# A change to a kernel

A Trainium2 kernel in raw Bass. Each change is traced through the code before it is run; then its result is given, and at the end why.

## The inputs

From the reference program:

~~~python
kernel_name = 'mk_flamingo_gated_d1_seqx_r4_69a3da'
~~~

The reference program's inputs, by name, type and shape:

~~~text
x: float32 [8, 256, 1024]
ctx_4096: float32 [8, 256, 1024]
g_xattn: float32 [1]
g_ffn: float32 [1]
L0_xattn_Wt: float32 [256, 256]
L0_xattn_Wp: float32 [256, 256]
L0_xattn_Wg: float32 [256, 256]
L0_xattn_Wz: float32 [256, 32]
L0_xattn_gn_w: float32 [256]
L0_xattn_gn_b: float32 [256]
L0_ffn_A_w: float32 [512, 1024]
L0_ffn_B_w: float32 [1024, 512]
L0_ffn_Wq_w: float32 [16, 1024]
L0_ffn_keys: float32 [64, 16]
~~~

## The kernel

This version passes the check below. Parts that the changes do not touch are left out, as marked.

~~~python
import concourse.bass as bass
from concourse import mybir
from contextlib import ExitStack
import math
def flamingo_block(nc, x, ctx, xT, cT, wt, wzT, wpT, wg, aT, bT, wq, keysT, norms, out):
    f32 = mybir.dt.float32
    f32r = mybir.dt.float32r
    ALU = mybir.AluOpType
    ACT = mybir.ActivationFunctionType
    NB, T, P, D = x.shape
    C = T * P
    HALF = 512
    NH = D // HALF
    GROUP = 32
    GPT = P // GROUP
    NN = aT.shape[2]
    RD, NE = keysT.shape
    RANK = NN // NE
    KD = D // P
    KN = NN // P
    KH = KD // 2
    ZC = NN + NE
    ZH = ZC // 2
    E0 = ZH // RANK
    E1 = NE - E0
    EPS = 1e-5
    FFN_SCALE = 32 / 16
    TAKEN = -3.0e38
    USES = T * NH
    N_LOTS = KD + KN * NH
    SLOTS = 4
    with ExitStack() as stack:
        def sb(name, shape, dt=f32):
            return stack.enter_context(nc.sbuf_tensor(name, shape, dt))
        def sem(name):
            return stack.enter_context(nc.semaphore(name))
        def sems(name, n):
            return [sem(f"{name}{i}") for i in range(n)]
        A_hi, A_lo = sb("A_hi", [P, KD, ZC], f32r), sb("A_lo", [P, KD, ZC], f32r)
        B_hi, B_lo = sb("B_hi", [P, KN, D], f32r), sb("B_lo", [P, KN, D], f32r)
        Wp_hi, Wp_lo = sb("Wp_hi", [P, T, C], f32r), sb("Wp_lo", [P, T, C], f32r)
        Wu_hi, Wu_lo = sb("Wu_hi", [P, T, C], f32r), sb("Wu_lo", [P, T, C], f32r)
        Wg_sb = sb("Wg_sb", [P, T, C])
        x_sb, c_sb, raw = sb("x_sb", [P, T, D]), sb("c_sb", [P, T, D]), sb("raw", [P, KD, C])
        c_hi, c_lo = sb("c_hi", [P, T, D], f32r), sb("c_lo", [P, T, D], f32r)
        xT_hi, xT_lo = sb("xT_hi", [P, KD, C], f32r), sb("xT_lo", [P, KD, C], f32r)
        cT_hi, cT_lo = sb("cT_hi", [P, KD, C], f32r), sb("cT_lo", [P, KD, C], f32r)
        uw = [sb(f"uw{i}", [P, T, D]) for i in range(2)]
        hT_hi, hT_lo = sb("hT_hi", [P, T, KD * P], f32r), sb("hT_lo", [P, T, KD * P], f32r)
        zg_sb = sb("zg_sb", [P, NN])
        zT_hi, zT_lo = sb("zT_hi", [P, T, KN * P], f32r), sb("zT_lo", [P, T, KN * P], f32r)
        M_hi, M_lo = sb("M_hi", [P, T, C], f32r), sb("M_lo", [P, T, C], f32r)
        cb_sb, products = sb("cb_sb", [P, C]), sb("products", [P, T, C])
        ident, group_mean = sb("ident", [P, P]), sb("group_mean", [P, P])
        minus_half, eps = sb("minus_half", [P, T]), sb("eps", [P, T])
        norms_sb, tg, tg2, ntg = sb("norms_sb", [P, 2 + 2 * T]), sb("tg", [P, 2]), sb("tg2", [P, 1]), sb("ntg", [P, 1])
        gnw_t, gnb_t = sb("gnw_t", [P, T]), sb("gnb_t", [P, T])
        x_st, x_mv = sb("x_st", [P, T, NH * 6]), sb("x_mv", [P, T, 2])
        x_ve, x_rs, neg_x = sb("x_ve", [P, T]), sb("x_rs", [P, T]), sb("neg_x", [P, T])
        c_sum, beta = sb("c_sum", [P, T]), sb("beta", [P, T])
        u_st, u_mv, neg_u = sb("u_st", [P, T, NH * 6]), sb("u_mv", [P, T, 2]), sb("neg_u", [P, T])
        w_sq, w_ve, w_rs = sb("w_sq", [P, T]), sb("w_ve", [P, T]), sb("w_rs", [P, T])
        g_mean, u_dev = sb("g_mean", [P, T]), sb("u_dev", [P, T])
        att_var, va = sb("att_var", [P, 2 * T]), sb("va", [P, 2 * T])
        att, a2 = sb("att", [P, T]), sb("a2", [P, T])
        y_ve, y_rs = sb("y_ve", [P, T]), sb("y_rs", [P, T])
        slope, kappa, kappa0 = sb("slope", [P, T]), sb("kappa", [P, T]), sb("kappa0", [P, T])
        sc, sc1, sc2 = sb("sc", [P, NE]), sb("sc1", [P, NE]), sb("sc2", [P, NE])
        top_a, top_b, neg_max = sb("top_a", [P, 8]), sb("top_b", [P, 8]), sb("neg_max", [P, 1])
        ex, eg = sb("ex", [P, NE]), sb("eg", [P, NE])
        g_sum, g_rec, g_scale = sb("g_sum", [P, 1]), sb("g_rec", [P, 1]), sb("g_scale", [P, 1])
        flat0, flat1 = (uw[i][:, :, :].rearrange("p t d -> p (t d)") for i in range(2))
        wt_nat = flat0[:, 0:HALF].rearrange("p (t c) -> p t c", t=T)
        wz_sb = flat0[:, HALF:HALF + T * P].rearrange("p (t o) -> p t o", t=T)
        wq_sb = flat0[0:RD, D - C:2 * D - C]
        keys_sb = flat0[0:RD, 2 * D - C:2 * D - C + NE]
        wp_nat = zg_sb[:, :].rearrange("p (t c) -> p t c", t=T)
        def slot(j):
            return flat1[:, (j % SLOTS) * HALF:(j % SLOTS + 1) * HALF]
# ... lines 80 to 86 stand in the diff
            return flat1.rearrange("p (k c) -> p k c", k=KD) if n == 0 else raw[:, :, :]
        z_ps = [stack.enter_context(nc.psum_tensor(f"z_ps{i}", [P, HALF], f32)) for i in range(2)]
        t_ps = [stack.enter_context(nc.psum_tensor(f"t_ps{i}", [P, HALF], f32)) for i in range(2)]
        w_ps = [stack.enter_context(nc.psum_tensor(f"w_ps{i}", [P, HALF], f32)) for i in range(4)]
        x_in, c_in, xT_in, cT_in = sems("x_in", T), sems("c_in", T), sems("xT_in", NH), sems("cT_in", NH)
        norms_in, wt_in, wz_in, wq_in, keys_in, wp_in, wg_in = (
            sem("norms_in"), sem("wt_in"), sem("wz_in"), sem("wq_in"), sem("keys_in"), sem("wp_in"), sem("wg_in"))
        lot_in = sems("lot_in", N_LOTS)
        stored = sems("stored", T)
        pool_set, pool_step, dve_step = sem("pool_set"), sem("pool_step"), sem("dve_step")
        ident_done, mean_const, tanh_done, norms_done = (
            sem("ident_done"), sem("mean_const"), sem("tanh_done"), sem("norms_done"))
        wu_done, router_done, wu_hi_s, router_hi_s, wp_hi_s = (
            sem("wu_done"), sem("router_done"), sem("wu_hi_s"), sem("router_hi_s"), sem("wp_hi_s"))
        wu_lo_s, router_lo_s, wp_lo_s = sem("wu_lo_s"), sem("router_lo_s"), sem("wp_lo_s")
# ... lines 102 to 108 stand in the diff
        n_done, mean_sum, mean_read, att_rows = sem("n_done"), sem("mean_sum"), sem("mean_read"), sem("att_rows")
        va_sum, va_read, y_var, y_rstd = sem("va_sum"), sem("va_read"), sem("y_var"), sem("y_rstd")
        w_done, w_squared, w_rstd, kappa_done, res_done = (
            sem("w_done"), sem("w_squared"), sem("w_rstd"), sem("kappa_done"), sem("res_done"))
        hT_done, hT_hi_s, hT_lo_s = sem("hT_done"), sem("hT_hi_s"), sem("hT_lo_s")
        z_done, max_done, exp_done, zg_done = sem("z_done"), sem("max_done"), sem("exp_done"), sem("zg_done")
        zT_done, zT_hi_s, zT_lo_s = sem("zT_done"), sem("zT_hi_s"), sem("zT_lo_s")
        out_done, out_added = sem("out_done"), sem("out_added")
        block = stack.enter_context(nc.Block())
        def per_tile(n, t):
            return T * n + t + 1
        def per_use(n, k):
            return USES * n + k + 1
        def half_of(h):
            return slice(h * KH, (h + 1) * KH)
        def use(k):
            t, h = divmod(k, NH)
            return t, slice(h * HALF, (h + 1) * HALF)
        @block.sync
# ... lines 128 to 141 stand in the diff
                        sp.wait_ge(xt_done, per_tile(n - 1, t))
                    sp.dma_start(x_sb[:, t, :], x[n, t]).then_inc(x_in[t], 16)
            def load_c(n):
                for t in range(T):
                    if n > 0:
                        sp.wait_ge(w_done, per_tile(n - 1, t))
                    sp.dma_start(c_sb[:, t, :], ctx[n, t]).then_inc(c_in[t], 16)
            def load_lot(j):
                if j < SLOTS:
                    for h in range(NH):
                        sp.wait_ge(cT_lo_s, per_tile(0, h))
                else:
                    sp.wait_ge(lot_lo_s, j - SLOTS + 1)
# ... lines 155 to 187 stand in the diff
            for k in range(USES):
                t, cols = use(k)
                sp.wait_ge(out_added, per_use(NB - 1, k))
                sp.dma_start(out[NB - 1, t][:, cols], uw[(NB - 1) % 2][:, t, cols]).then_inc(stored[t], 16)
            for t in range(T):
                sp.wait_ge(stored[t], 16 * (NB - 1 + NH))
        @block.gpsimd
        def _(pool):
# ... lines 196 to 198 left out
            pool.wait_ge(pool_set, 3)
            pool.affine_select(out=ident[:, :], in_=ident[:, :], compare_op=ALU.not_equal, fill=1.0,
                               base=0, pattern=[[-1, P]], channel_multiplier=1).then_inc(ident_done, 1)
            steps = [0]
            def step(instruction):
                instruction.then_inc(pool_step, 1)
# ... lines 205 to 229 stand in the diff
            def y_root(n):
                pool.wait_ge(y_var, n + 1)
                pool.tensor_tensor(y_rs[:, :], y_ve[:, :], minus_half[:, :], ALU.pow).then_inc(y_rstd, 1)
            def w_root(n):
                pool.wait_ge(w_squared, per_tile(n, T - 1))
# ... lines 235 to 273 stand in the diff
                for t in range(T):
                    act.wait_ge(c_in[t], 16 * (n + 1))
                    act.activation(c_hi[:, t, :], c_sb[:, t, :], ACT.Copy,
                                   accum_out=c_sum[:, t:t + 1]).then_inc(c_hi_s, 1)
            def cb_copy(n):
                act.wait_ge(cb_done, n + 1)
                if n > 0:
                    act.wait_ge(M_fixed, per_tile(n - 1, T - 1))
                act.activation(cb_sb[:, :], t_ps[1][:, 0:C], ACT.Copy).then_inc(cb_s, 1)
            def M_high(n):
                act.wait_ge(x_rstd, n + 1)
# ... lines 285 to 288 left out
            def u_copy(n):
                for k in range(USES):
                    t, cols = use(k)
                    if k % NH == 0:
                        act.wait_ge(u_mean, per_tile(n, t))
                        if n == 1:
                            act.wait_ge(lot_lo_s, N_LOTS)
                        elif n > 1:
                            act.wait_ge(stored[t], 16 * (n - 1))
                    act.activation(uw[n % 2][:, t, cols], w_ps[k][:, :], ACT.Identity,
                                   bias=neg_u[:, t:t + 1]).then_inc(u_copied, 1)
# ... lines 300 to 306 left out
            def hT_high(t, n):
                for g in range(2):
                    act.wait_ge(hT_done, per_use(n, 2 * t + g))
                    act.activation(hT_hi[:, t, g * HALF:(g + 1) * HALF], t_ps[g][:, :],
                                   ACT.Copy).then_inc(hT_hi_s, 1)
            def residual(n):
                act.wait_ge(kappa_done, n + 1)
                act.wait_ge(w_squared, per_tile(n, T - 1))
                act.wait_ge(hT_done, per_use(n, USES - 1))
                for t in range(T):
                    act.activation(uw[n % 2][:, t, :], uw[n % 2][:, t, :], ACT.Identity,
                                   bias=kappa[:, t:t + 1]).then_inc(res_done, 1)
            def exps(t, n):
                act.wait_ge(max_done, per_tile(n, t))
                act.activation(ex[:, :], sc[:, :], ACT.Exp, bias=neg_max[:, 0:1]).then_inc(exp_done, 1)
            def zT_high(t, n):
                act.wait_ge(zT_done, per_tile(n, t))
                act.activation(zT_hi[:, t, :], t_ps[0][:, :], ACT.Copy).then_inc(zT_hi_s, 1)
# ... lines 325 to 380 stand in the diff
            exps(1, NB - 1)
            zT_high(1, NB - 1)
        @block.vector
        def _(dve):
            steps = [0]
            def step(instruction):
                instruction.then_inc(dve_step, 1)
                steps[0] += 1
            def settle():
                dve.wait_ge(dve_step, steps[0])
            def lot_low(j):
# ... lines 392 to 402 stand in the diff
                    for h in range(NH):
                        step(dve.bn_stats(x_st[:, t, 6 * h:6 * h + 6], x_sb[:, t, h * HALF:(h + 1) * HALF]))
                settle()
                for t in range(T):
                    step(dve.bn_aggr(x_mv[:, t, :], x_st[:, t, :]))
                settle()
                dve.tensor_scalar(x_ve[:, :], x_mv[:, :, 1], EPS, None, ALU.add).then_inc(x_var, 1)
                step(dve.tensor_scalar(neg_x[:, :], x_mv[:, :, 0], -1.0, None, ALU.mult))
            def minus_means(n):
                dve.wait_ge(c_hi_s, per_tile(n, T - 1))
                dve.scalar_tensor_tensor(beta[:, :], c_sum[:, :], ntg[:, 0:1], x_mv[:, :, 0],
                                         ALU.mult, ALU.subtract).then_inc(beta_done, 1)
            def gram_fix(n):
                dve.wait_ge(cb_s, n + 1)
                settle()
                for t in range(T):
                    dve.wait_ge(gram_done, per_tile(n, t))
                    dve.scalar_tensor_tensor(w_ps[t][:, 0:C], cb_sb[:, :], neg_x[:, t:t + 1], w_ps[t][:, 0:C],
                                             ALU.mult, ALU.add).then_inc(M_fixed, 1)
# ... lines 422 to 426 left out
            def u_statistics(n):
                for t in range(T):
                    for h in range(NH):
                        k = NH * t + h
                        dve.wait_ge(u_done, per_use(n, k))
                        step(dve.bn_stats(u_st[:, t, 6 * h:6 * h + 6], w_ps[k][:, :]))
                    settle()
                    instruction = dve.bn_aggr(u_mv[:, t, :], u_st[:, t, :])
                    instruction.then_inc(u_stats, 1)
                    dve.wait_ge(u_stats, per_tile(n, t))
                    dve.tensor_scalar(neg_u[:, t:t + 1], u_mv[:, t, 0:1], -1.0, None, ALU.mult).then_inc(u_mean, 1)
            def att_reduce(n):
                dve.wait_ge(n_done, n + 1)
                for t in range(T):
                    last = dve.tensor_tensor_reduce(out=products[:, t, :], in0=z_ps[0][:, t * C:(t + 1) * C],
# ... lines 442 to 482 left out
            def hT_low(t, n):
                for g in range(2):
                    at = (slice(None), t, slice(g * HALF, (g + 1) * HALF))
                    dve.wait_ge(hT_hi_s, per_use(n, 2 * t + g))
                    dve.tensor_tensor(hT_lo[at], t_ps[g][:, :], hT_hi[at].bitcast(f32),
                                      ALU.subtract).then_inc(hT_lo_s, 1)
            def zT_low(t, n):
                dve.wait_ge(zT_hi_s, per_tile(n, t))
                dve.tensor_tensor(zT_lo[:, t, :], t_ps[0][:, :], zT_hi[:, t, :].bitcast(f32),
                                  ALU.subtract).then_inc(zT_lo_s, 1)
            def gate(t, n, banks=z_ps):
# ... lines 494 to 518 left out
                for i, (e, k) in enumerate(((0, E0), (E0, E1))):
                    last = dve.scalar_tensor_tensor(
# ... lines 521 to 523 left out
                last.then_inc(zg_done, 1)
            def add_out(k, n):
                t, cols = use(k)
                dve.wait_ge(res_done, per_tile(n, t))
                dve.wait_ge(out_done, per_use(n, k))
                dve.scalar_tensor_tensor(uw[n % 2][:, t, cols], w_ps[k][:, :], tg2[:, 0:1], uw[n % 2][:, t, cols],
                                         ALU.mult, ALU.add).then_inc(out_added, 1)
            step(dve.memset(group_mean[:, :], 0.0))
            settle()
# ... lines 533 to 588 stand in the diff
                slopes(m, lambda: zT_low(1, b))
                w_tiles(m)
# ... lines 591 to 600 stand in the diff
            add_out(0, NB - 1)
            zT_low(1, NB - 1)
            for k in range(1, USES):
                add_out(k, NB - 1)
        @block.tensor
# ... lines 606 to 612 stand in the diff
                            pe.wait_ge(xT_lo_s, per_tile(n, k // KH))
                            pe.wait_ge(cT_lo_s, per_tile(n, k // KH))
                        for a, c in ((xT_hi, cT_hi), (xT_hi, cT_lo), (xT_lo, cT_hi)):
                            last = pe.matmul(w_ps[t][:, 0:C], a[:, k, t * P:(t + 1) * P], c[:, k, :],
                                             start=(k == 0 and a is xT_hi and c is cT_hi),
                                             stop=(k == KD - 1 and a is xT_lo))
                    last.then_inc(gram_done, 1)
                    if t == 0:
                        between()
            def ctx_sums(n):
                pe.wait_ge(c_hi_s, per_tile(n, T - 1))
                if n > 0:
                    pe.wait_ge(hT_lo_s, per_use(n - 1, USES - 1))
                for t in range(T):
                    last = pe.matmul(t_ps[1][:, t * P:(t + 1) * P], c_sum[:, t:t + 1].to_broadcast([P, P]),
# ... lines 628 to 637 stand in the diff
                        if k == 0:
                            pe.wait_ge(c_lo_s, per_tile(n, c))
                        for w, v in ((Wu_hi, c_hi), (Wu_hi, c_lo), (Wu_lo, c_hi)):
                            last = pe.matmul(w_ps[k][:, :], w[:, c, rows], v[:, c, cols],
                                             start=(c == 0 and w is Wu_hi and v is c_hi),
                                             stop=(c == T - 1 and w is Wu_lo))
                    last.then_inc(u_done, 1)
            def n_product(n):
                pe.wait_ge(M_lo_s, per_tile(n, T - 1))
                if n > 0:
                    pe.wait_ge(zg_done, per_tile(n - 1, T - 1))
                for t in range(T):
                    for c in range(T):
                        for w, v in ((Wp_hi, M_hi), (Wp_hi, M_lo), (Wp_lo, M_hi)):
                            last = pe.matmul(z_ps[0][:, t * C:(t + 1) * C], w[:, c, t * P:(t + 1) * P], v[:, c, :],
                                             start=(c == 0 and w is Wp_hi and v is M_hi),
                                             stop=(c == T - 1 and w is Wp_lo))
                last.then_inc(n_done, 1)
            def group_means(n):
                pe.wait_ge(u_stats, per_tile(n, T - 1))
                pe.wait_ge(cb_s, n + 1)
                pe.matmul(t_ps[1][:, 0:T], group_mean[:, :], u_mv[:, :, 0], start=True,
                          stop=True).then_inc(mean_sum, 1)
# ... lines 661 to 664 left out
            def hT(t, n):
                pe.wait_ge(w_done, per_tile(n, t))
                for g in range(2):
                    if t > 0:
                        pe.wait_ge(hT_lo_s, per_use(n, g))
                    elif g == 0 and n > 0:
                        pe.wait_ge(zT_lo_s, per_tile(n - 1, T - 1))
                    elif g == 1:
                        pe.wait_ge(va_read, n + 1)
                    for k in range(4):
                        d = (4 * g + k) * P
                        last = pe.transpose(t_ps[g][:, k * P:k * P + P], uw[n % 2][:, t, d:d + P], ident[:, :])
                    last.then_inc(hT_done, 1)
            def z_product(t, n, banks=z_ps, gated=None):
                for k in range(KD):
# ... lines 680 to 684 left out
                    for h, w in ((hT_hi, A_hi), (hT_hi, A_lo), (hT_lo, A_hi)):
                        for i in range(2):
                            last = pe.matmul(banks[i][:, 0:ZH], h[:, t, row], w[:, k, i * ZH:(i + 1) * ZH],
# ... lines 688 to 691 left out
                last.then_inc(z_done, 1)
            def zT(t, n):
                pe.wait_ge(zg_done, per_tile(n, t))
                if t == 0:
                    pe.wait_ge(hT_lo_s, per_use(n, USES - NH))
                else:
                    pe.wait_ge(zT_lo_s, per_tile(n, t - 1))
                for k in range(KN):
                    last = pe.transpose(t_ps[0][:, k * P:k * P + P], zg_sb[:, k * P:k * P + P], ident[:, :])
                last.then_inc(zT_done, 1)
            def out_product(k, n, middle=None):
                t, cols = use(k)
                pe.wait_ge(zT_lo_s, per_tile(n, t))
                if n + 1 < NB:
# ... lines 706 to 712 stand in the diff
                                         start=(j == 0 and z is zT_hi and w is B_hi),
                                         stop=(j == KN - 1 and z is zT_lo))
                    if j == KN // 2 - 1 and middle:
                        middle()
                last.then_inc(out_done, 1)
            pe.wait_ge(wt_in, 16)
            pe.wait_ge(wz_in, 16)
            for o in range(T):
                for c in range(T):
# ... lines 722 to 742 stand in the diff
            pe.wait_ge(router_lo_s, 1)
# ... lines 744 to 762 stand in the diff
            z_product(1, last_n, w_ps[NH:USES], lambda: zT(0, last_n))
            out_product(0, last_n)
            out_product(1, last_n, lambda: zT(1, last_n))
            out_product(2, last_n)
            out_product(3, last_n)
def kernel(**inputs):
# ... lines 769 to 777 left out
    wzT = np.zeros((128, 2, 128), np.float32)
    for i in range(8):
        t, at = i // 4, slice((i % 4) * 32, (i % 4) * 32 + 32)
        wzT[at, t, at] = wz[i * 32:(i + 1) * 32].T
# ... lines 782 to 811 left out
~~~

## The check

Each version is built for the chip and then run in the instruction-level simulator with its race detector on. The run must end, and the outputs must be finite and agree with the reference within bounds. A version can fail by a data race, a semaphore race, a deadlock, NaN or inf, wrong values, a read of memory that it has not written, or a refusal by the build. The simulator fills memory that was never written with NaN and refuses most reads of bytes that still belong to an earlier tile.

## Change 1, to the kernel above

~~~diff
--- before.py
+++ after.py
@@ -80,7 +80,7 @@
         def lot_dest(j):
             if j < KD:
                 return A_hi[:, j, 0:NN], A_lo[:, j, 0:NN]
-            i, h = divmod(j - KD, NH)
+            h, i = divmod(j - KD, KN)
             cols = slice(h * HALF, (h + 1) * HALF)
             return B_hi[:, i, cols], B_lo[:, i, cols]
         def raw_ctx(n):
@@ -102,7 +102,8 @@
         lot_hi_s, lot_lo_s = sem("lot_hi_s"), sem("lot_lo_s")
         c_hi_s, c_lo_s = sem("c_hi_s"), sem("c_lo_s")
         xT_hi_s, xT_lo_s, cT_hi_s, cT_lo_s = sem("xT_hi_s"), sem("xT_lo_s"), sem("cT_hi_s"), sem("cT_lo_s")
-        x_var, x_rstd, beta_done, xt_done = sem("x_var"), sem("x_rstd"), sem("beta_done"), sem("xt_done")
+        x_var, x_rstd, beta_done, x_shifted, xt_done = (
+            sem("x_var"), sem("x_rstd"), sem("beta_done"), sem("x_shifted"), sem("xt_done"))
         gram_done, cb_done, cb_s, M_fixed, M_hi_s, M_lo_s = (
             sem("gram_done"), sem("cb_done"), sem("cb_s"), sem("M_fixed"), sem("M_hi_s"), sem("M_lo_s"))
         u_done, u_mean, u_copied, u_stats = sem("u_done"), sem("u_mean"), sem("u_copied"), sem("u_stats")
@@ -128,14 +129,16 @@
         def _(sp):
             def load_xT(n):
                 for h in range(NH):
-                    if n > 0:
-                        sp.wait_ge(cT_lo_s if n > 1 else xT_lo_s, per_tile(n - 1, h))
+                    sp.wait_ge(cT_lo_s if n > 1 else xT_lo_s, per_tile(n - 1, h))
                     sp.dma_start(raw[:, half_of(h), :], xT[n][:, half_of(h), :]).then_inc(xT_in[h], 16)
             def load_cT(n):
                 for h in range(NH):
-                    if n > 0:
-                        sp.wait_ge(xT_lo_s, per_tile(n, h))
+                    sp.wait_ge(xT_lo_s, per_tile(n, h))
                     sp.dma_start(raw_ctx(n)[:, half_of(h), :], cT[n][:, half_of(h), :]).then_inc(cT_in[h], 16)
+            def load_first_transposes():
+                for h in range(NH):
+                    sp.dma_start(raw[:, half_of(h), :], xT[0][:, half_of(h), :]).then_inc(xT_in[h], 16)
+                    sp.dma_start(raw_ctx(0)[:, half_of(h), :], cT[0][:, half_of(h), :]).then_inc(cT_in[h], 16)
             def load_x(n):
                 for t in range(T):
                     if n > 0:
@@ -155,33 +158,37 @@
                 if j < KD:
                     sp.dma_start(slot(j), aT[j]).then_inc(lot_in[j], 16)
                 else:
-                    i, h = divmod(j - KD, NH)
+                    h, i = divmod(j - KD, KN)
                     sp.dma_start(slot(j), bT[i][:, h * HALF:(h + 1) * HALF]).then_inc(lot_in[j], 16)
             def store(n, t):
                 sp.wait_ge(out_added, per_use(n, NH * t + NH - 1))
                 sp.dma_start(out[n, t], uw[n % 2][:, t, :]).then_inc(stored[t], 16)
-            load_xT(0)
-            load_cT(0)
             load_c(0)
+            load_first_transposes()
             load_x(0)
+            sp.dma_start(wp_nat, wpT).then_inc(wp_in, 16)
+            sp.dma_start(wq_sb, wq).then_inc(wq_in, 16)
+            sp.dma_start(keys_sb, keysT).then_inc(keys_in, 16)
+            sp.dma_start(Wg_sb[:, :, :], wg).then_inc(wg_in, 16)
             for j in range(SLOTS):
                 load_lot(j)
             load_xT(1)
             for j in range(SLOTS, KD):
                 load_lot(j)
-            load_cT(1)
             load_x(1)
             load_c(1)
-            for j in range(KD, N_LOTS):
+            for j in range(KD, KD + KN):
+                load_lot(j)
+            load_cT(1)
+            for j in range(KD + KN, N_LOTS):
                 load_lot(j)
             load_xT(2)
             for b in range(NB - 1):
                 if b + 2 < NB:
                     load_x(b + 2)
                     load_cT(b + 2)
+                    load_c(b + 2)
                 store(b, 0)
-                if b + 2 < NB:
-                    load_c(b + 2)
                 if b + 3 < NB:
                     load_xT(b + 3)
                 store(b, 1)
@@ -205,25 +212,24 @@
                 steps[0] += 1
             def settle():
                 pool.wait_ge(pool_step, steps[0])
-            def xT_low(n):
-                for h in range(NH):
-                    pool.wait_ge(xT_hi_s, per_tile(n, h))
-                    pool.tensor_tensor(xT_lo[:, half_of(h), :], raw[:, half_of(h), :],
-                                       xT_hi[:, half_of(h), :].bitcast(f32), ALU.subtract).then_inc(xT_lo_s, 1)
-            def cT_low(n):
-                for h in range(NH):
-                    pool.wait_ge(cT_hi_s, per_tile(n, h))
-                    pool.tensor_tensor(cT_lo[:, half_of(h), :], raw[:, half_of(h), :],
-                                       cT_hi[:, half_of(h), :].bitcast(f32), ALU.subtract).then_inc(cT_lo_s, 1)
-            def x_plus_ctx(n):
+            def xT_low(h, n):
+                pool.wait_ge(xT_hi_s, per_tile(n, h))
+                pool.tensor_tensor(xT_lo[:, half_of(h), :], raw[:, half_of(h), :],
+                                   xT_hi[:, half_of(h), :].bitcast(f32), ALU.subtract).then_inc(xT_lo_s, 1)
+            def cT_low(h, n):
+                pool.wait_ge(cT_hi_s, per_tile(n, h))
+                pool.tensor_tensor(cT_lo[:, half_of(h), :], raw[:, half_of(h), :],
+                                   cT_hi[:, half_of(h), :].bitcast(f32), ALU.subtract).then_inc(cT_lo_s, 1)
+            def c_low(n):
+                for t in range(T):
+                    pool.wait_ge(c_hi_s, per_tile(n, t))
+                    pool.tensor_tensor(c_lo[:, t, :], c_sb[:, t, :], c_hi[:, t, :].bitcast(f32),
+                                       ALU.subtract).then_inc(c_lo_s, 1)
+            def x_shift(n):
                 pool.wait_ge(beta_done, n + 1)
-                pool.wait_ge(c_lo_s, per_tile(n, T - 1))
-                for t in range(T):
-                    step(pool.tensor_scalar(c_sb[:, t, :], c_sb[:, t, :], tg[:, 0:1], beta[:, t:t + 1],
-                                            ALU.mult, ALU.add))
-                for t in range(T):
-                    settle()
-                    pool.tensor_tensor(c_sb[:, t, :], c_sb[:, t, :], x_sb[:, t, :], ALU.add).then_inc(xt_done, 1)
+                for t in range(T):
+                    pool.tensor_scalar(x_sb[:, t, :], x_sb[:, t, :], 1.0, beta[:, t:t + 1], ALU.mult,
+                                       ALU.add).then_inc(x_shifted, 1)
             def x_root(n):
                 pool.wait_ge(x_var, n + 1)
                 pool.tensor_tensor(x_rs[:, :], x_ve[:, :], minus_half[:, :], ALU.pow).then_inc(x_rstd, 1)
@@ -235,39 +241,50 @@
                 step(pool.tensor_tensor(w_ve[:, :], w_sq[:, :], eps[:, :], ALU.add))
                 settle()
                 pool.tensor_tensor(w_rs[:, :], w_ve[:, :], minus_half[:, :], ALU.pow).then_inc(w_rstd, 1)
-            xT_low(0)
-            for b in range(-1, NB - 1):
+            x_root(0)
+            x_shift(0)
+            y_root(0)
+            pool.wait_ge(w_done, per_tile(0, T - 1))
+            xT_low(0, 1)
+            w_root(0)
+            xT_low(1, 1)
+            for b in range(NB - 1):
                 m, nn = b + 1, b + 2
+                if b == 0:
+                    cT_low(0, m)
+                    cT_low(1, m)
                 x_root(m)
-                x_plus_ctx(m)
+                c_low(m)
                 if nn < NB:
-                    xT_low(nn)
+                    xT_low(0, nn)
+                    xT_low(1, nn)
                 y_root(m)
+                pool.wait_ge(w_done, per_tile(m, T - 1))
                 if nn < NB:
-                    cT_low(nn)
+                    cT_low(0, nn)
                 w_root(m)
+                if nn < NB:
+                    cT_low(1, nn)
         @block.scalar
         def _(act):
+            act.dma_start(wz_sb, wzT).then_inc(wz_in, 16)
             act.dma_start(wt_nat, wt).then_inc(wt_in, 16)
-            act.dma_start(wz_sb, wzT).then_inc(wz_in, 16)
-            act.dma_start(wq_sb, wq).then_inc(wq_in, 16)
-            act.dma_start(keys_sb, keysT).then_inc(keys_in, 16)
-            act.dma_start(wp_nat, wpT).then_inc(wp_in, 16)
             act.dma_start(norms_sb[:, :], norms).then_inc(norms_in, 16)
-            act.dma_start(Wg_sb[:, :, :], wg).then_inc(wg_in, 16)
-            def xT_high(n):
+            def xT_high(h, n):
                 if n > 0:
                     act.wait_ge(gram_done, per_tile(n - 1, T - 1))
-                for h in range(NH):
-                    act.wait_ge(xT_in[h], 16 * (n + 1))
-                    act.activation(xT_hi[:, half_of(h), :], raw[:, half_of(h), :], ACT.Copy).then_inc(xT_hi_s, 1)
-            def cT_high(n):
+                act.wait_ge(xT_in[h], 16 * (n + 1))
+                act.activation(xT_hi[:, half_of(h), :], raw[:, half_of(h), :], ACT.Copy).then_inc(xT_hi_s, 1)
+            def cT_high(h, n):
                 if n > 0:
                     act.wait_ge(gram_done, per_tile(n - 1, T - 1))
-                for h in range(NH):
-                    act.wait_ge(cT_in[h], 16 * (n + 1))
-                    act.activation(cT_hi[:, half_of(h), :], raw_ctx(n)[:, half_of(h), :],
-                                   ACT.Copy).then_inc(cT_hi_s, 1)
+                act.wait_ge(cT_in[h], 16 * (n + 1))
+                act.activation(cT_hi[:, half_of(h), :], raw_ctx(n)[:, half_of(h), :], ACT.Copy).then_inc(cT_hi_s, 1)
+            def x_shift(n):
+                act.wait_ge(beta_done, n + 1)
+                for t in range(T):
+                    act.activation(x_sb[:, t, :], x_sb[:, t, :], ACT.Identity,
+                                   bias=beta[:, t:t + 1]).then_inc(x_shifted, 1)
             def c_high(n):
                 if n > 0:
                     act.wait_ge(u_done, per_use(n - 1, USES - 1))
@@ -325,56 +342,65 @@
             def lot_high(j):
                 act.wait_ge(lot_in[j], 16)
                 act.activation(lot_dest(j)[0], slot(j), ACT.Copy).then_inc(lot_hi_s, 1)
-            act.wait_ge(wp_in, 16)
-            act.activation(Wp_hi[:, :, :], wp_nat, ACT.Copy).then_inc(wp_hi_s, 1)
+            act.wait_ge(norms_in, 16)
+            act.activation(tg[:, :], norms_sb[:, 0:2], ACT.Tanh).then_inc(tanh_done, 1)
             act.wait_ge(wu_done, 1)
             act.activation(Wu_hi[:, :, :], z_ps[0][:, :].rearrange("p (t c) -> p t c", t=T),
                            ACT.Copy).then_inc(wu_hi_s, 1)
+            c_high(0)
+            for h in range(NH):
+                xT_high(h, 0)
+                cT_high(h, 0)
+            u_copy(0)
+            cb_copy(0)
+            act.wait_ge(wp_in, 16)
+            act.activation(Wp_hi[:, :, :], wp_nat, ACT.Copy).then_inc(wp_hi_s, 1)
             act.wait_ge(router_done, 1)
             act.activation(A_hi[:, :, NN:ZC], z_ps[1][:, :].rearrange("p (k e) -> p k e", k=KD),
                            ACT.Copy).then_inc(router_hi_s, 1)
-            act.wait_ge(norms_in, 16)
-            act.activation(tg[:, :], norms_sb[:, 0:2], ACT.Tanh).then_inc(tanh_done, 1)
-            xT_high(0)
-            cT_high(0)
-            c_high(0)
-            cb_copy(0)
             M_high(0)
-            u_copy(0)
-            for j in range(SLOTS):
+            for j in range(KD):
                 lot_high(j)
-            xT_high(1)
-            for j in range(SLOTS, KD):
-                lot_high(j)
+            for h in range(NH):
+                xT_high(h, 1)
             w_square(0)
             hT_high(0, 0)
-            cT_high(1)
+            hT_high(1, 0)
             for b in range(NB - 1):
                 m, nn = b + 1, b + 2
-                hT_high(1, b)
                 c_high(m)
-                residual(b)
+                if b > 0:
+                    residual(b)
                 exps(0, b)
+                if b == 0:
+                    for h in range(NH):
+                        cT_high(h, m)
+                    residual(b)
+                x_shift(m)
+                if b == 0:
+                    for j in range(KD, KD + KN):
+                        lot_high(j)
+                    exps(1, b)
+                    zT_high(0, b)
+                    for j in range(KD + KN, N_LOTS):
+                        lot_high(j)
                 cb_copy(m)
                 M_high(m)
-                zT_high(0, b)
-                if nn < NB and b > 0:
-                    xT_high(nn)
-                if b == 0:
-                    for j in range(KD, N_LOTS):
-                        lot_high(j)
-                exps(1, b)
+                if b > 0:
+                    zT_high(0, b)
+                if nn < NB:
+                    for h in range(NH):
+                        xT_high(h, nn)
+                if b > 0:
+                    exps(1, b)
                 u_copy(m)
                 zT_high(1, b)
-                if nn < NB and b == 0:
-                    xT_high(nn)
-                if nn < NB and b > 0:
-                    cT_high(nn)
+                if nn < NB:
+                    for h in range(NH):
+                        cT_high(h, nn)
                 w_square(m)
                 hT_high(0, m)
-                if nn < NB and b == 0:
-                    cT_high(nn)
-            hT_high(1, NB - 1)
+                hT_high(1, m)
             residual(NB - 1)
             exps(0, NB - 1)
             zT_high(0, NB - 1)
@@ -392,11 +418,12 @@
                 hi, lo = lot_dest(j)
                 dve.wait_ge(lot_hi_s, j + 1)
                 dve.tensor_tensor(lo, slot(j), hi.bitcast(f32), ALU.subtract).then_inc(lot_lo_s, 1)
-            def c_low(n):
-                for t in range(T):
-                    dve.wait_ge(c_hi_s, per_tile(n, t))
-                    dve.tensor_tensor(c_lo[:, t, :], c_sb[:, t, :], c_hi[:, t, :].bitcast(f32),
-                                       ALU.subtract).then_inc(c_lo_s, 1)
+            def x_plus_ctx(n):
+                dve.wait_ge(c_lo_s, per_tile(n, T - 1))
+                for t in range(T):
+                    dve.wait_ge(x_shifted, per_tile(n, t))
+                    dve.scalar_tensor_tensor(c_sb[:, t, :], c_sb[:, t, :], tg[:, 0:1], x_sb[:, t, :],
+                                             ALU.mult, ALU.add).then_inc(xt_done, 1)
             def x_stats(n):
                 for t in range(T):
                     dve.wait_ge(x_in[t], 16 * (n + 1))
@@ -533,56 +560,71 @@
             for g in range(GPT):
                 rows = slice(g * GROUP, g * GROUP + GROUP)
                 dve.memset(group_mean[rows, rows], 1.0 / GROUP).then_inc(mean_const, 1)
-            dve.wait_ge(wp_hi_s, 1)
-            dve.tensor_tensor(Wp_lo[:, :, :], wp_nat, Wp_hi[:, :, :].bitcast(f32), ALU.subtract).then_inc(wp_lo_s, 1)
             dve.wait_ge(wu_hi_s, 1)
             dve.tensor_tensor(Wu_lo[:, :, :], z_ps[0][:, :].rearrange("p (t c) -> p t c", t=T),
                               Wu_hi[:, :, :].bitcast(f32), ALU.subtract).then_inc(wu_lo_s, 1)
-            dve.wait_ge(router_hi_s, 1)
-            dve.tensor_tensor(A_lo[:, :, NN:ZC], z_ps[1][:, :].rearrange("p (k e) -> p k e", k=KD),
-                              A_hi[:, :, NN:ZC].bitcast(f32), ALU.subtract).then_inc(router_lo_s, 1)
+            for t in range(T):
+                dve.wait_ge(c_hi_s, per_tile(0, t))
+                dve.tensor_tensor(c_lo[:, t, :], c_sb[:, t, :], c_hi[:, t, :].bitcast(f32),
+                                  ALU.subtract).then_inc(c_lo_s, 1)
             dve.wait_ge(tanh_done, 1)
             step(dve.tensor_scalar(gnw_t[:, :], norms_sb[:, 2:2 + T], tg[:, 0:1], None, ALU.mult))
             step(dve.tensor_scalar(gnb_t[:, :], norms_sb[:, 2 + T:2 + 2 * T], tg[:, 0:1], None, ALU.mult))
             step(dve.tensor_scalar(tg2[:, :], tg[:, 1:2], FFN_SCALE, None, ALU.mult))
             step(dve.tensor_scalar(ntg[:, :], tg[:, 0:1], -1.0 / D, None, ALU.mult))
             for h in range(NH):
+                dve.wait_ge(xT_hi_s, per_tile(0, h))
+                dve.tensor_tensor(xT_lo[:, half_of(h), :], raw[:, half_of(h), :],
+                                  xT_hi[:, half_of(h), :].bitcast(f32), ALU.subtract).then_inc(xT_lo_s, 1)
                 dve.wait_ge(cT_hi_s, per_tile(0, h))
                 dve.tensor_tensor(cT_lo[:, half_of(h), :], raw_ctx(0)[:, half_of(h), :],
                                   cT_hi[:, half_of(h), :].bitcast(f32), ALU.subtract).then_inc(cT_lo_s, 1)
-            c_low(0)
+            u_statistics(0)
             x_stats(0)
             settle()
             minus_means(0)
+            dve.wait_ge(wp_hi_s, 1)
+            dve.tensor_tensor(Wp_lo[:, :, :], wp_nat, Wp_hi[:, :, :].bitcast(f32), ALU.subtract).then_inc(wp_lo_s, 1)
+            x_plus_ctx(0)
             gram_fix(0)
             M_low(0)
-            u_statistics(0)
+            dve.wait_ge(router_hi_s, 1)
+            dve.tensor_tensor(A_lo[:, :, NN:ZC], z_ps[1][:, :].rearrange("p (k e) -> p k e", k=KD),
+                              A_hi[:, :, NN:ZC].bitcast(f32), ALU.subtract).then_inc(router_lo_s, 1)
+            lot_low(0)
             dve.wait_ge(wg_in, 16)
             att_reduce(0)
             group_deviation(0)
             def first_lots():
-                for j in range(SLOTS):
-                    lot_low(j)
+                lot_low(1)
             slopes(0, first_lots)
             w_tiles(0)
             offsets(0)
+            for j in range(2, SLOTS):
+                lot_low(j)
+            hT_low(0, 0)
             for j in range(SLOTS, KD):
                 lot_low(j)
-            hT_low(0, 0)
+            hT_low(1, 0)
             for b in range(NB - 1):
                 m = b + 1
-                hT_low(1, b)
-                c_low(m)
                 x_stats(m)
                 minus_means(m)
                 gate(0, b)
+                if b == 0:
+                    for j in range(KD, KD + KN):
+                        lot_low(j)
+                    gate(1, b, w_ps[NH:USES])
+                    zT_low(0, b)
+                    for j in range(KD + KN, N_LOTS):
+                        lot_low(j)
+                    x_plus_ctx(m)
                 gram_fix(m)
                 M_low(m)
-                zT_low(0, b)
-                if b == 0:
-                    for j in range(KD, N_LOTS):
-                        lot_low(j)
-                gate(1, b)
+                if b > 0:
+                    zT_low(0, b)
+                    x_plus_ctx(m)
+                    gate(1, b)
                 u_statistics(m)
                 att_reduce(m)
                 group_deviation(m)
@@ -591,10 +633,10 @@
                 offsets(m)
                 add_out(0, b)
                 add_out(1, b)
+                hT_low(0, m)
                 add_out(2, b)
-                hT_low(0, m)
+                hT_low(1, m)
                 add_out(3, b)
-            hT_low(1, NB - 1)
             gate(0, NB - 1)
             zT_low(0, NB - 1)
             gate(1, NB - 1, w_ps[NH:USES])
@@ -606,7 +648,9 @@
         def _(pe):
             def gram(n, between):
                 for t in range(T):
-                    if n >= 2:
+                    if n == 0:
+                        pe.wait_ge(u_copied, per_use(n, t))
+                    elif n >= 2:
                         pe.wait_ge(out_added, per_use(n - 2, t))
                     for k in range(KD):
                         if k % KH == 0 and t == 0:
@@ -628,10 +672,13 @@
                                      ident[:, :], start=True, stop=True)
                 last.then_inc(cb_done, 1)
             def u_product(n):
-                pe.wait_ge(M_lo_s, per_tile(n, T - 1))
+                if n > 0:
+                    pe.wait_ge(M_lo_s, per_tile(n, T - 1))
                 for k in range(USES):
                     t, cols = use(k)
                     rows = slice(t * P, t * P + P)
+                    if k == NH and n == 1:
+                        pe.wait_ge(zg_done, per_tile(0, T - 1))
                     if k >= T and n >= 2:
                         pe.wait_ge(out_added, per_use(n - 2, k))
                     for c in range(T):
@@ -706,7 +753,7 @@
                     pe.wait_ge(u_copied, per_use(n + 1, k))
                 for j in range(KN):
                     if n == 0 and t == 0:
-                        pe.wait_ge(lot_lo_s, KD + NH * j + k + 1)
+                        pe.wait_ge(lot_lo_s, KD + KN * k + j + 1)
                     row = slice(j * P, j * P + P)
                     for z, w in ((zT_hi, B_hi), (zT_hi, B_lo), (zT_lo, B_hi)):
                         last = pe.matmul(w_ps[k][:, :], z[:, t, row], w[:, j, cols],
@@ -722,21 +769,22 @@
                     last = pe.matmul(z_ps[0][:, c * C + o * P:c * C + o * P + P], wt_nat[:, o, c * P:c * P + P],
                                      wz_sb[:, o, :], start=True, stop=True)
             last.then_inc(wu_done, 1)
-            pe.wait_ge(wq_in, 16)
-            pe.wait_ge(keys_in, 16)
-            for k in range(KD):
-                last = pe.matmul(z_ps[1][:, k * NE:k * NE + NE], wq_sb[:, k * P:k * P + P], keys_sb,
-                                 start=True, stop=True)
-            last.then_inc(router_done, 1)
             pe.wait_ge(ident_done, 1)
             pe.wait_ge(mean_const, GPT)
-            gram(0, lambda: None)
-            ctx_sums(0)
             pe.wait_ge(wu_lo_s, 1)
             u_product(0)
+            def router():
+                ctx_sums(0)
+                pe.wait_ge(wq_in, 16)
+                pe.wait_ge(keys_in, 16)
+                for k in range(KD):
+                    last = pe.matmul(z_ps[1][:, k * NE:k * NE + NE], wq_sb[:, k * P:k * P + P], keys_sb,
+                                     start=True, stop=True)
+                last.then_inc(router_done, 1)
+            gram(0, router)
+            group_means(0)
             pe.wait_ge(wp_lo_s, 1)
             n_product(0)
-            group_means(0)
             group_att_var(0)
             hT(0, 0)
             hT(1, 0)
@@ -744,19 +792,23 @@
             for b in range(NB - 1):
                 m = b + 1
                 z_product(0, b)
-                gram(m, lambda: ctx_sums(m))
-                zT(0, b)
-                z_product(1, b)
+                if b == 0:
+                    pe.wait_ge(u_copied, per_use(0, USES - 1))
+                    z_product(1, b, w_ps[NH:USES])
+                    zT(0, b)
+                    gram(m, lambda: ctx_sums(m))
+                else:
+                    gram(m, lambda: ctx_sums(m))
+                    zT(0, b)
+                    z_product(1, b)
                 u_product(m)
                 n_product(m)
+                zT(1, b)
                 group_means(m)
-                zT(1, b)
                 out_product(0, b, lambda: group_att_var(m))
                 out_product(1, b)
-                out_product(2, b)
-                hT(0, m)
-                out_product(3, b)
-                hT(1, m)
+                out_product(2, b, lambda: hT(0, m))
+                out_product(3, b, lambda: hT(1, m))
             last_n = NB - 1
             z_product(0, last_n)
             pe.wait_ge(out_added, per_use(last_n - 1, USES - 1))
~~~

### Trace

1. Hunks in order.
 - `lot_dest`: B lots are numbered `h, i = divmod(j - KD, KN)`.
 - Semaphores: `x_shifted` is new.
 - sync: `load_first_transposes` is added. The `wp`, `wq`, `keys` and `wg` loads move here from scalar, and `load_cT(1)` and `load_c` move.
 - gpsimd: `xT_low` and `cT_low` split by half, `c_low` and `x_shift` arrive, and `x_plus_ctx` leaves.
 - scalar: the highs split by half and `x_shift` is added. `u_copy(0)` now stands before the waits on `wp_in` and `router_done`.
 - vector: `x_plus_ctx` becomes a fused op, and the prologue and loop are reordered.
 - tensor: `gram(0)` waits on `u_copied`. `u_product(0)` comes before gram and `router` becomes its between-callback. Block 0 uses `w_ps[2:4]` for `z_product(1)`.

2. Sizes. `wzT` has shape (128, 2, 128), so P = 128, T = 2 and C = 256. `out_product(3, ...)` over four `w_ps` banks gives USES = 4, so NH = 2, D = 1024 and KD = 8. `zg_sb` viewed as (t c) gives NN = 512 and KN = 4. N_LOTS is 8 + 4·2 = 16. The router result fills `z_ps[1]` at k·NE, so NE is at most 64.

3. Lot numbering. For j = 8, divmod(0, 4) gives h = 0, i = 0. For j = 12, h = 1, i = 0. For j = 15, h = 1, i = 3. `lot_dest` and `load_lot` agree. The tensor engine waits for `KD + KN * k + j + 1`: k = 0, j = 0 needs 9 and k = 1, j = 3 needs 16. Those are lots 8 and 15, the halves that are read. The numbering is consistent.

4. First transposes. `raw` receives xT and `raw_ctx(0)` is `flat1`, that is `uw[1]`; both are unused at the start. `load_lot(0)` writes slots in `flat1` after `sp.wait_ge(cT_lo_s, per_tile(0, h))`, reaching 2. `load_xT(1)` waits for `xT_lo_s` at 1 and 2, so `raw` has been read. Both reuses are guarded.

5. Fused x path. `x_stats(0)` reads `x_sb`, then `minus_means` raises `beta_done`. The gpsimd `x_shift(0)` waits for 1, rewrites `x_sb` and raises `x_shifted` to 1 and 2. The vector op waits for those and for `c_lo_s` at 2. For n = 1 the scalar engine raises `x_shifted` to 3 and 4 after `beta_done` 2, and `beta_done` 2 follows the vector engine's `x_plus_ctx(0)`. The old result was tg·c + beta + x, and the new one is the same sum. `load_x(1)` waits for `xt_done`, raised by the vector op that reads `x_sb` last.

6. Can the prologue stall? The scalar engine produces `Wu_hi`, `c_hi` and the transposes' high parts, none behind a router result. The vector engine answers with `Wu_lo`, `c_lo`, `xT_lo` and `cT_lo`, then enters `u_statistics(0)`. `u_product(0)` needs `wu_lo_s` and `c_lo_s`, both already supplied. `u_stats` gives `u_mean`, which releases `u_copy(0)`; that gives `u_copied`, which releases gram t = 0. After t = 0, `router()` runs `ctx_sums(0)`, which frees `cb_copy(0)`. The chain moves.

7. Banks in the prologue. `u_product(0)` fills `w_ps[0..3]`. Gram t = 0 waits for `u_copied` 1 and t = 1 for 2. `u_copy` for k = 0 and 1 follows `u_mean` of t = 0, raised after both `bn_stats` reads. Overwriting `w_ps[0]` and `w_ps[1]` is therefore ordered behind both readers.

8. `u_copy(0)` writes `uw[0]`. Which setup data is still there? `wt_nat` is flat0 columns 0 to 511 and `wz_sb` is 512 to 767; both are read before `wu_done`, for which the scalar engine waits earlier. That covers the first two tenants only.

9. The other two tenants are `wq_sb = flat0[0:RD, D - C:2 * D - C]`, columns 768 to 1791, and `keys_sb`, from 1792 up to at most 1855. `u_copy(0)` with k = 0 writes columns 0 to 511, k = 1 writes 512 to 1023, k = 2 writes 1024 to 1535 and k = 3 writes 1536 to 2047. So k = 1 overlaps `wq_sb` at 768 to 1023, k = 2 lies wholly inside it, and k = 3 covers its rest and all of `keys_sb`. RD partitions starting at 0 are shared whatever RD is.

10. Who orders those writes behind the reads? The reader is `router()`: `pe.wait_ge(wq_in, 16)`, `pe.wait_ge(keys_in, 16)`, then the matmuls on `wq_sb[:, k * P:k * P + P]` and `keys_sb`. It runs after gram t = 0, which begins after `pe.wait_ge(u_copied, per_use(n, t))` = 1. The scalar side, `u_copy(0)`, is printed in full. It waits for `u_mean` 1 and 3 − 1 = 2, and with n = 0 neither the `lot_lo_s` nor the `stored` branch applies. `act.wait_ge(router_done, 1)` now comes after `u_copy(0)`, whereas before it stood in front. `u_mean` rests on `u_done`, which precedes the router on the tensor engine and proves nothing about it.

11. The DMA side has the same gap. The loads `sp.dma_start(wq_sb, wq)` and `sp.dma_start(keys_sb, keysT)` are waited for only by the tensor engine in `router()`. The scalar engine waits for neither before k = 1 to 3. The Trainium skill's DMA page says that the completion semaphore is the ordering available, so the DMA write and the activation write to columns 768 and up are unordered too.

12. Effect in time. Gram t = 0 is 8·3 = 24 matmuls and `ctx_sums` follows, while the scalar engine performs k = 1 at once and k = 2 and 3 when the second `u_mean` arrives. The router would probably read u values as query weights, which would also give wrong router scores. Conversely, a late DMA would spoil u.

13. Later places. In block 0 the tensor engine waits for `u_copied` 4 before `z_product(1, b, w_ps[NH:USES])`, and `u_product(1)` waits for `zg_done` 2 at k = 2, so those borrowed banks are guarded. The scalar order `exps(1, 0)` then `zT_high(0, 0)` matches the vector order `gate(1)` then `zT_low(0)`; the body of `gate` is partly left out.

14. Weighing. The numbering, the fused x path and the borrowed banks hold. The prologue puts `u_copy(0)` over `wq_sb` and `keys_sb` with no wait tying it to their DMA writes or to the router's reads. That absence holds on every schedule, and the race detector should meet it before any output is compared. Wrong values would be the consequence behind it. The forecast is a data race in SBUF on `uw[0]`.

Verdict before the run: it fails with a data race (chance of passing: 3 in 100).

### Result

The version failed with a data race.

~~~text
RaceCondition: Single-core race (core 0)
WRITE(uw0) without proper synchronization with prior op WRITE(uw0) that updates wq_in to 16, but this WRITE only waited on wq_in >= 0. The prior op is SDMA packets on HWDGE queue of SP (qSPDynamicHW) engines 0,1,2,3,4,5,6,7,8,9,10,11,12,13,14,15 (#9 on engine 0).
Prior Instruction I-61 :  SP DMACopy out=[dt.float32@uw0_set+768:[[2048, 16], [1, 1024]]] in=[dt.float32@in_wq_set:[[1024, 16], [1, 1024]]] queue=qSPDynamicHW mode=Copy oob_is_err=True cce_op=AluOpType.bypass single_packet=False ant_dge_precooked=True  update:S[wq_in]+=16
Current Instruction I-441 : ACT Activation out=[dt.float32@uw0_set+512:[[2048, 128], [1, 512]]] in=[dt.float32@w_ps1_set:[[512, 128], [1, 512]], dt.float32@neg_u_set:[[2, 128], [1, 1]], 1, 0] func=ActivationFunctionType.Identity  update:S[u_copied]++1
~~~

## Trying a fix

Steps 10 and 11 already found this. I-61 is the `wq_sb` load at `uw0` offset 768, and I-441 is `u_copy(0)` at k = 1, columns 512 to 1023, with only `wq_in >= 0` known. This repair puts router reads before those writes. A bare wait would deadlock through `u_copied`, so `router()` must also precede `gram(0)`.

~~~diff
--- before.py
+++ after.py
@@ -352,9 +352,9 @@
                 xT_high(h, 0)
                 cT_high(h, 0)
+            act.wait_ge(router_done, 1)
             u_copy(0)
             cb_copy(0)
             act.wait_ge(wp_in, 16)
             act.activation(Wp_hi[:, :, :], wp_nat, ACT.Copy).then_inc(wp_hi_s, 1)
-            act.wait_ge(router_done, 1)
             act.activation(A_hi[:, :, NN:ZC], z_ps[1][:, :].rearrange("p (k e) -> p k e", k=KD),
                            ACT.Copy).then_inc(router_hi_s, 1)
@@ -774,13 +774,11 @@
             pe.wait_ge(wu_lo_s, 1)
             u_product(0)
-            def router():
-                ctx_sums(0)
-                pe.wait_ge(wq_in, 16)
-                pe.wait_ge(keys_in, 16)
-                for k in range(KD):
-                    last = pe.matmul(z_ps[1][:, k * NE:k * NE + NE], wq_sb[:, k * P:k * P + P], keys_sb,
-                                     start=True, stop=True)
-                last.then_inc(router_done, 1)
-            gram(0, router)
+            pe.wait_ge(wq_in, 16)
+            pe.wait_ge(keys_in, 16)
+            for k in range(KD):
+                last = pe.matmul(z_ps[1][:, k * NE:k * NE + NE], wq_sb[:, k * P:k * P + P], keys_sb,
+                                 start=True, stop=True)
+            last.then_inc(router_done, 1)
+            gram(0, lambda: ctx_sums(0))
             group_means(0)
             pe.wait_ge(wp_lo_s, 1)
~~~

`router_done` now follows both DMA waits and every router read, and `u_copy(0)` follows it. The router needs no `u_copied`, and its loads stand before any gated load, so no cycle forms. The remaining risk is a hidden fault later: lots 2 and 3 are lowered only after `offsets(0)`, whose waits are left out, and the block 0 order rests partly on the left-out body of `gate`. A pass is more likely than not. Chance of passing: 77 in 100.

The patched version passed the check.

The run confirms that the order closes the race; it was not run on a chip. It cures the fault. Two claims of the try are too strong: "A bare wait would deadlock" and "must also precede" hold only for a wait before all of `u_copy(0)`. The `u_copied` 1 of k = 0 releases gram t = 0 and `router()`, so a wait before k = 1 was another place. The patch gives up the router inside gram and an early k = 0. The forecast's risks rested on left-out lines.

## Why change 1 failed

The rule that decides is the message's: where the first write is a DMA's, a second write to the same bytes must wait for the first. The Trainium skill's DMA page agrees that the completion semaphore is the ordering available. In the passing kernel `act.wait_ge(router_done, 1)` stood before `u_copy(0)`, and the router matmuls waited for both loads. A chip could be harmed: a late load could spoil u, and the router likely reads u as weights. Not run.

The trace in hindsight. The forecast was right, and by the true cause. Steps 9 to 11 decide the case and hold; the message reports the DMA pair of step 11. Recounted: columns 768 to 1023, 24 matmuls in gram t = 0, lots 8 and 15, waits 9 and 16. The result settles RD, left open in step 9, as 16. The second harm, the router read of step 10, is absent from the patched version too, since `router_done` is raised after those reads and `u_copy(0)` waits for it. Step 13 rested partly on the left-out body of `gate`, and step 12's timing is a likelihood.

To carry over. When a change moves an engine's write earlier past a wait, list every view that aliases the written buffer and find, for each one, the wait that orders its load and its last read before the write.
